# A change to a kernel

A Trainium2 kernel in raw Bass. Each change is traced through the code before it is run; then its result is given, and at the end why.

## The inputs

The reference program's inputs, by name, type and shape:

~~~text
L0_attn_x: float32 [4, 1024, 128]
L0_attn_wq: float32 [128, 128]
L0_attn_wk: float32 [128, 128]
L0_attn_wv: float32 [128, 128]
L0_attn_wo: float32 [128, 128]
L0_attn_bo: float32 [128]
L0_attn_cw1: float32 [16, 32, 1]
L0_attn_cb1: float32 [16, 32]
L0_attn_cw2: float32 [16, 32, 32]
L0_attn_cb2: float32 [16, 32]
L0_attn_cw3: float32 [16, 1, 32]
L0_attn_cb3: float32 [16, 1]
L0_ffn_router_w: float32 [8, 128]
L0_ffn_w1: float32 [8, 128, 512]
L0_ffn_b1: float32 [8, 512]
L0_ffn_w2: float32 [8, 512, 128]
L0_ffn_b2: float32 [8, 128]
L1_attn_Wqkv: float32 [384, 128]
L1_attn_Wout: float32 [128, 128]
L1_attn_alpha: float32 [16, 4]
L1_attn_beta: float32 [16, 4]
L1_ffn_Wqkv: float32 [6, 128, 3072]
L1_ffn_q_scale: float32 [6, 64]
L1_ffn_k_scale: float32 [6, 64]
L1_ffn_Wo: float32 [6, 1024, 128]
L1_ffn_ln_g: float32 [6, 128]
L1_ffn_ln_b: float32 [6, 128]
L1_ffn_W1: float32 [6, 128, 682]
L1_ffn_b1: float32 [6, 682]
L1_ffn_W2: float32 [6, 341, 128]
L1_ffn_b2: float32 [6, 128]
~~~

## The kernel

This version passes the check below. Parts that the changes do not touch are left out, as marked.

~~~python
from contextlib import ExitStack, contextmanager
import numpy as np
import concourse.bass as bass
from concourse import mybir
F32 = mybir.dt.float32
BF16 = mybir.dt.bfloat16
I32 = mybir.dt.int32
ALU = mybir.AluOpType
ACT = mybir.ActivationFunctionType
AX = mybir.AxisListType
P = 128
D = 128
BATCH = 4
SEQ = 1024
NT = BATCH * SEQ // P
TB = SEQ // P
# ... lines 17 to 19 left out
    def sem(name):
        taken.append(nc.alloc_semaphore(name=f"{prefix}_{name}"))
        return taken[-1]
# ... lines 23 to 27 left out
def layernorm_rows(nc, name, src, dst, const, residual=False, first=None, last=None, park=None):
    with ExitStack() as ctx:
        sem = ctx.enter_context(stage_semaphores(nc, name))
# ... lines 31 to 34 left out
        part = ctx.enter_context(nc.sbuf_tensor(f"{name}_part", [P, TB, D], F32))
# ... lines 36 to 81 left out
def local_attention_stage(nc, y_all, const, dram):
    H, DH, WIN = 16, 8, 7
    PAD = WIN // 2
    WH = WIN * H
    with ExitStack() as ctx:
        def sb(name, shape, dt=F32):
            return ctx.enter_context(nc.sbuf_tensor("a_" + name, shape, dt))
        sem = ctx.enter_context(stage_semaphores(nc, "a"))
        ident = const["ident"]
        w_qkv = sb("w_qkv", [P, 3, D])
# ... lines 92 to 98 left out
        qt = sb("qt", [P, SEQ])
        kt = sb("kt", [P, SEQ + 2 * PAD])
# ... lines 101 to 106 left out
        rec = sb("rec", [P, TB, H])
# ... lines 108 to 130 left out
        sc_ready, sub_ready, exp_ready, fw_ready, fw_turned, fwt_ready, spread_done, out_done, stored = (
            sem(s) for s in ("sc_ready", "sub_ready", "exp_ready", "fw_ready", "fw_turned", "fwt_ready", "spread_done", "out_done", "stored"))
# ... lines 133 to 290 left out
def experts_stage(nc, y_all, const, dram):
    E, HID = 8, 512
    CAP = max(1, int(SEQ * 2.0 / E) + 1)
    HC = HID // P
    with ExitStack() as ctx:
        def sb(name, shape, dt=F32):
            return ctx.enter_context(nc.sbuf_tensor("b_" + name, shape, dt))
        sem = ctx.enter_context(stage_semaphores(nc, "b"))
        ident = const["ident"]
        router = sb("router", [P, E])
        ones = sb("ones", [P, P])
        before = sb("before", [P, P])
# ... lines 303 to 314 left out
        count = sb("count", [P, BATCH * E])
# ... lines 316 to 326 left out
        part = sb("part", [P, TB, D])
        ph = [ctx.enter_context(nc.psum_tensor(f"b_ph{k}", [P, 512], F32)) for k in range(4)]
        py = [ctx.enter_context(nc.psum_tensor(f"b_py{k}", [P, 4, D], F32)) for k in range(2)]
        pm = [ctx.enter_context(nc.psum_tensor(f"b_pm{k}", [P, 512], F32)) for k in range(2)]
        c_in, ones_ready, xin_ready, turned, xt_ready, routed, logit_ready = (
            sem(s) for s in ("c_in", "ones_ready", "xin_ready", "turned", "xt_ready", "routed", "logit_ready"))
# ... lines 333 to 342 left out
        with nc.Block() as block:
            @block.sync
            def _(eng):
                eng.dma_start(router[:, :], dram["b_router"]).then_inc(c_in, 16)
                eng.dma_start(before[:, :], dram["b_before"]).then_inc(c_in, 16)
                def step(b, e, m, u, n):
                    eng.wait_ge(expert_used, n * 2)
                    one = bass.ds(e, 1)
# ... lines 351 to 357 left out
            def _(eng):
# ... lines 359 to 364 left out
            def _(eng):
# ... lines 366 to 373 left out
                for n in range(NT):
                    mm = eng.matmul(ph[0][:, n * E:(n + 1) * E], xt[:, n * P:(n + 1) * P], router[:, :], start=True, stop=True,
                                    skip_group_check=True)
# ... lines 377 to 405 left out
            def _(eng):
# ... lines 407 to 425 left out
            def _(eng):
# ... lines 427 to 446 left out
                rows = score[:].rearrange("p b e t -> p (b e) t")
# ... lines 448 to 465 left out
                eng.tensor_reduce(count[:, :], above[:], AX.X, ALU.add).then_inc(count_ready, 1)
# ... lines 467 to 487 left out
                def step(b, e, m, u, n):
                    eng.wait_ge(w_in[u], (n + 1) * (16 * W_DMAS))
                    for half in range(2):
                        tiles = slice(4 * half, 4 * half + 4)
                        eng.wait_ge(y_done, m * 2 + half + 1)
                        eng.tensor_tensor(part[:, tiles, :], py[half][:], b2[u][:, :].unsqueeze(1).broadcast_to((P, 4, D)), ALU.add).then_inc(part_done, 1)
                        eng.drain()
                        gate = gates[:, bass.ds(m, 1), tiles].rearrange("p a t -> p (a t)").unsqueeze(2).broadcast_to((P, 4, D))
                        eng.tensor_tensor(part[:, tiles, :], part[:, tiles, :], gate, ALU.mult)
                        eng.drain()
                        rows_out = y_all[:, bass.ds(b * TB + 4 * half, 4), :]
                        eng.tensor_tensor(rows_out, rows_out, part[:, tiles, :], ALU.add)
                        eng.drain()
                    eng.sem_inc(expert_used, 1)
                pairs(eng, step)
def fourier_attention_stage(nc, y_all, const, dram):
    H, DH = 16, 8
    GROUP = 4
    Q_PART = (0, 0, 1, 0, 1, 2)
    K_PART = (0, 1, 0, 2, 1, 0)
    ROWS = 8 * len(Q_PART)
    FEAT = 2 * ROWS
    with ExitStack() as ctx:
        def sb(name, shape, dt=F32):
            return ctx.enter_context(nc.sbuf_tensor("c_" + name, shape, dt))
        sem = ctx.enter_context(stage_semaphores(nc, "c"))
        ident = const["ident"]
        ident_b = sb("ident_b", [P, P], BF16)
        mask_q = sb("mask_q", [P, P], BF16)
        mask_k = sb("mask_k", [P, P], BF16)
        w_qkv = sb("w_qkv", [P, 3, D])
        w_out = sb("w_out", [P, D])
        place = sb("place", [12, P])
        basis = sb("basis", [12, SEQ])
        xin = sb("xin", [P, TB, D])
        xt = sb("xt", [P, SEQ])
        qf = sb("qf", [P, SEQ])
        kf = sb("kf", [P, SEQ])
        qparts = sb("qparts", [P, 3, SEQ], BF16)
# ... lines 527 to 533 stand in the diff
        negm = sb("negm", [P, GROUP * TB])
        mrest = sb("mrest", [GROUP * TB, P])
        mrow = sb("mrow", [GROUP * TB, 2, P], BF16)
        ots = sb("ots", [P, 2, 512])
        rec = sb("rec", [P, 4, GROUP])
        on = sb("on", [P, TB, D])
# ... lines 540 to 548 stand in the diff
            d = 4 * blk
            return full + [[(d, 0, 512, 0, True)], [(d + 1, 128, 384, 0, True), (d + 3, 384, 128, 384, True)],
                           [(d + 2, 256, 256, 0, True)]]
        S2 = [(blk, hh, c, k == 0) for blk in range(2) for hh in range(GROUP) for k, c in enumerate(chunks(blk))]
        N1, N2 = GROUP * len(S1), len(S2)
# ... lines 554 to 559 stand in the diff
            sem(s) for s in ("xin_ready", "turned", "xt_ready", "qkv_done", "qkv_ready", "hi_ready"))
        s1_ready, mx_done, negm_ready, m_turned, m_ready, m_out, m_in = (
            sem(s) for s in ("s1_ready", "mx_done", "negm_ready", "m_turned", "m_ready", "m_out", "m_in"))
        vg_ready, s2_ready, exp_done, pv_done, o_read, o_turned, on_ready = (
            sem(s) for s in ("vg_ready", "s2_ready", "exp_done", "pv_done", "o_read", "o_turned", "on_ready"))
# ... lines 565 to 623 stand in the diff
                    mm.then_inc(turned, 1)
                    eng.wait_ge(xt_ready, b + 1)
                    for k in range(2):
# ... lines 627 to 693 stand in the diff
                    mm.then_inc(on_turned, 1)
                    eng.wait_ge(ont_ready, b + 1)
                    for t in range(TB):
                        mm = eng.matmul(ps[:, 2 + t // 4, (t % 4) * P:(t % 4 + 1) * P], ont[:, t * P:(t + 1) * P], w_out[:, :],
# ... lines 698 to 703 stand in the diff
            def _(eng):
                eng.wait_ge(f_done, 1)
                eng.activation(kf[:, :], flat(ps[:, 0:2, :]), ACT.Copy).then_inc(f_ready, 1)
# ... lines 707 to 713 stand in the diff
                        eng.wait_ge(qkv_done, 3 * b + k + 1)
                        if k == 0:
                            eng.wait_ge(parts_ready, b + 1)
                            eng.wait_ge(out_dram_done, b * 32 + 16)
                        eng.activation(dst[:, :], flat(ps[:, 2 + 2 * k:4 + 2 * k, :]), ACT.Copy,
                                       scale=(float(DH) ** -0.5 if k == 0 else 1.0)).then_inc(qkv_ready, 1)
                        eng.drain()
# ... lines 721 to 799 stand in the diff
    FF = int(D * 4 * 2 / 3)
    FFC = [(0, 128), (128, 128), (256, FF - 256)]
    TB = SEQ // P
    TILES = LAYERS * NT
    FFO = [(2,) + FFC[2], (0,) + FFC[0], (1,) + FFC[1]]
    FB = 2 * P
    with ExitStack() as ctx:
        def sb(name, shape, dt=F32):
            return ctx.enter_context(nc.sbuf_tensor("d_" + name, shape, dt))
        sem = ctx.enter_context(stage_semaphores(nc, "d"))
        ident, neg_half = const["ident"], const["neg_half"]
        y_all = token_rows(y_store)
# ... lines 812 to 820 left out
        qk_scale_rows = sb("qk_scale_rows", [P, 2, 2, DH])
        rot = sb("rot", [P, 2, 2, 2, TB, DH])
        mask = sb("mask", [P, TB, 2 * WIN], BF16)
        ident_b = sb("ident_b", [P, P], BF16)
# ... lines 825 to 829 left out
        qk_raw = sb("qk_raw", [P, 2, HEADS, DH])
        qk_sq = sb("qk_sq", [P, 2, HEADS, DH])
# ... lines 832 to 838 left out
        qt = sb("qt", [P, 8, P])
        kt = sb("kt", [P, 8, WIN + P])
# ... lines 841 to 858 left out
        def bank(b):
            return pair[b // 2][:, b % 2, :]
        QK_AT = ((2, 0, 3, 6), (6, 4, 5, 1))
        TURN_AT = ((7, 0, 5, 4), (7, 6, 5, 7))
        V_AT = ((2, 0), (1, 4))
        SP = [pair[k][:].rearrange("p o (j c) -> p o j c", c=2 * WIN) for k in (2, 1)]
# ... lines 865 to 867 left out
        zeroed, begun, begun_act, begun_dve, ended, ended_act, ended_dve, tmp_act, tmp_dve = (
            sem(s) for s in ("zeroed", "begun", "begun_act", "begun_dve", "ended", "ended_act", "ended_dve", "tmp_act", "tmp_dve"))
        tab_in, weights_in, rot_in, rot_ready = sem("tab_in"), sem("weights_in"), sem("rot_in"), sem("rot_ready")
        passed, kcarry = sem("passed"), sem("kcarry")
# ... lines 872 to 890 left out
        def run(eng, slot, layer_start=None, half_way=None):
# ... lines 892 to 915 left out
        with nc.Block() as block:
            @block.sync
            def _(eng):
                for dst, src in ((mask, "d_mask"), (ident_b, "ident_b"), (center, "d_center"), (keep, "d_keep"), (mean_col, "d_mean_col")):
                    eng.dma_start(dst[:], dram[src]).then_inc(tab_in, 16)
                def load(layer, par):
                    one, to = bass.ds(layer, 1), bass.ds(par, 1)
# ... lines 923 to 933 left out
                def load_w2(l):
                    one = bass.ds(l, 1)
# ... lines 936 to 942 left out
                def slot(n, u, f):
                    if f:
# ... lines 945 to 950 left out
                        for w in range(4):
                            r = slice(32 * w, 32 * w + 32)
                            eng.dma_start(band[u][r, w, :, :], own_t[r, :, :]).then_inc(band_ready, 16)
                            to = band[u][32 * w - 32:32 * w, w, :, :] if w else band_prev[u][96:128, :, :]
# ... lines 955 to 991 left out
            def _(eng):
                eng.wait_ge(tab_in, 80)
                for g in range(8):
# ... lines 995 to 997 left out
                    got = bank(g % 4)
# ... lines 999 to 1194 left out
            def _(eng):
# ... lines 1196 to 1206 left out
                def slot(n, u, k, live):
                    p = u
                    a, s, f, g = live(0), live(1), live(2), live(3)
                    odd, late = u == 1 and live(5), u == 1 and live(7)
# ... lines 1211 to 1223 left out
                    def turned(c):
# ... lines 1225 to 1229 left out
                        src = bank(TURN_AT[u][c]).rearrange("p (j t) -> p j t", t=P)
# ... lines 1231 to 1307 left out
            def _(eng):
                eng.memset(ones[:, :], 1.0)
                eng.memset(xs[64:128, 0:4 * (SEQ + 1)].rearrange("p (b c) -> p b c", b=4)[:, :, 0:1], 0.0)
                for g in range(8):
                    eng.wait_ge(begun, g + 1)
                    got = bank(g % 4)
# ... lines 1314 to 1328 left out
                def slot(n, u, k, live):
# ... lines 1330 to 1352 left out
                    def rotated():
# ... lines 1354 to 1359 left out
                        heads = qk_part[1 - p][:].rearrange("p a h d -> p (a h) d")
                        eng.tensor_tensor(heads, heads, rnorm[:, :].unsqueeze(2).broadcast_to((P, 2 * HEADS, DH)),
                                          ALU.mult).then_inc(rope_ready, 1)
                    def centred():
                        eng.wait_ge(s_ready, n)
                        if g:
                            eng.wait_ge(blocks_ready, n - 2)
                        scored = SP[u].rearrange("p o j k -> p (o j) k")
                        eng.tensor_reduce(smax[:], scored, AX.X, ALU.max)
                        eng.drain()
                        eng.tensor_tensor(probs[1 - p][:], scored, smax[:, :].unsqueeze(2).broadcast_to((P, HEADS, 2 * WIN)),
                                          ALU.subtract).then_inc(sub_ready, 1)
                    if a:
                        par, i = eng.snap(parity(n)), eng.snap(n % TB)
                    def total():
# ... lines 1375 to 1379 left out
                        eng.reciprocal(prec[:], psum_row[:]).then_inc(rec_ready, 1)
                    def gated():
                        par_f = eng.snap(parity(n - 7))
                        for at, (c, lo, w) in enumerate(FFO):
# ... lines 1384 to 1386 left out
                            eng.scalar_tensor_tensor(out=hid[0:w, c, :], in0=bank(W1_AT[c])[0:w, FB:2 * FB],
                                                     scalar=b1[0:w, bass.ds(par_f, 1), c:c + 1].rearrange("p l c -> p (l c)"), in1=gate[0:w, c, :],
                                                     op0=ALU.add, op1=ALU.mult).then_inc(hid_ready, 1)
                    def second_residual():
                        par_f, at = eng.snap(parity(n - 8)), eng.snap(column(n - 8))
                        eng.wait_ge(w2_ready, k - 3)
                        for r, up in halves:
                            mm = eng.scalar_tensor_tensor(out=xs[r, bass.ds(at + up, FB)], in0=bank(W2_AT)[r, 0:FB],
                                                          scalar=b2[r, bass.ds(par_f, 1), :].rearrange("p l c -> p (l c)"),
                                                          in1=x1s[r, bass.ds(at + up, FB)], op0=ALU.add, op1=ALU.add)
                        mm.then_inc(x2_ready, 1)
                    def normalised():
# ... lines 1399 to 1401 left out
                        eng.tensor_tensor(xn[:, :], cx[:, :], bank(BC_AT)[:, 0:FB], ALU.mult)
                        eng.drain()
                        gb = ln_gb[:, bass.ds(par_f, 1), :].rearrange("p l c -> p (l c)")
                        eng.tensor_scalar(xn[:, :], xn[:, :], gb[:, 0:1], gb[:, 1:2], ALU.mult, ALU.add).then_inc(xn_ready, 1)
                    def first_residual():
                        at = eng.snap(column(n - 5))
                        eng.wait_ge(wo_ready, k - 1)
                        for r, up in halves:
                            mm = eng.tensor_tensor(x1s[r, bass.ds(at + up, FB)], xs[r, bass.ds(at + up, FB)], bank(WO_AT)[r, 0:FB], ALU.add)
                        mm.then_inc(x1_ready, 1)
                    if s:
                        rotated()
                    if u == 0:
                        if live(6):
                            eng.wait_ge(var_done, k - 2)
                            eng.tensor_scalar(var_eps[:, :], bank(VAR_AT)[:, 0:2], 1e-5, None, ALU.add).then_inc(ve_ready, 1)
                        if a:
                            cosine(0)
                        if live(8):
                            second_residual()
                        if f:
                            total()
                        if a:
# ... lines 1425 to 1434 stand in the diff
                        if f:
                            total()
                        if live(7):
                            gated()
                        if f:
                            blocks()
                        if live(5):
                            first_residual()
# ... lines 1443 to 1452 stand in the diff
                        eng.wait_ge(ended, g - 1)
                    at = (g // 2) * (SEQ + 1) + (g % 2) * 512 + 1
                    eng.tensor_copy(qk_part[g % 2][64:128].rearrange("p a h d -> p (a h d)")[:, 0:512], xs[64:128, at:at + 512]).then_inc(tmp_dve, 1)
                    if g % 2 == 1:
                        eng.wait_ge(ended, g + 1)
                        eng.tensor_copy(y_all[:, 4 * g:4 * g + 4, :], bank(1).rearrange("p (t d) -> p t d", d=D)).then_inc(ended_dve, 1)
                eng.wait_ge(ended_dve, 4)
            @block.gpsimd
            def _(eng):
                for z in (v_prev[0][:, :], v_prev[1][:, :], kt[:, :, 0:WIN], band[0][:], band[1][:]):
                    eng.memset(z, 0.0)
                eng.drain().then_inc(zeroed, 1)
                def layer_start(l):
                    eng.wait_ge(rot_ready, l + 1)
                    eng.sem_inc(passed, 1)
                def slot(n, u, k, live):
                    a, s, f = live(0), live(1), live(2)
                    even = u == 0 and live(6)
                    if even:
# ... lines 1472 to 1474 left out
                        eng.tensor_tensor(rstd_diag[:], ident[:, :].unsqueeze(1).broadcast_to((P, 2, P)), rstd[:, :].unsqueeze(2).broadcast_to((P, 2, P)),
                                          ALU.mult).then_inc(diag_ready, 1)
                    def normalise():
                        eng.wait_ge(rec_ready, n - 1)
                        eng.tensor_tensor(probs[u][:], probs[u][:], prec[:, :].unsqueeze(2).broadcast_to((P, HEADS, 2 * WIN)),
                                          ALU.mult).then_inc(pn_ready, 1)
# ... lines 1481 to 1503 left out
def build(nc, dram, out):
    with ExitStack() as ctx:
        def sb(name, shape, dt=F32):
            return ctx.enter_context(nc.sbuf_tensor(name, shape, dt))
        x_store = sb("x_all", [P, NT * D + BATCH])
        y_store = sb("y_all", [P, NT * D + BATCH])
        x_all, y_all = token_rows(x_store), token_rows(y_store)
        x_parked = nc.dram_tensor("x_parked", (P, NT * D), F32, kind="Internal").ap()
        const = {"ident": sb("ident", [P, P]), "neg_half": sb("neg_half", [P, 64])}
        made = ctx.enter_context(nc.semaphore("made"))
        with nc.Block() as block:
            @block.sync
            def _(eng):
                eng.dma_start(const["ident"][:, :], dram["ident"]).then_inc(made, 16)
                eng.wait_ge(made, 16)
            @block.gpsimd
            def _(eng):
# ... lines 1521 to 1533 left out
def tables():
# ... lines 1535 to 1546 left out
    for which, s in enumerate((scale, np.float32(1.0) / scale)):
# ... lines 1548 to 1569 left out
    parts = []
    for _ in range(3):
# ... lines 1572 to 1579 left out
def kernel(**inputs):
# ... lines 1581 to 1604 left out
    place = np.zeros((3, 4, 16, 2, 4), np.float32)
# ... lines 1606 to 1613 left out
    dram, ins = {}, {}
    for name in used:
        a = np.ascontiguousarray(arrays[name])
        ins["in_" + name] = a
        dram[name] = nc.dram_tensor("in_" + name, a.shape, mybir.dt.from_np(a.dtype), kind="ExternalInput").ap()
# ... lines 1619 to 1621 left out
~~~

## The check

Each version is built for the chip and then run in the instruction-level simulator with its race detector on. The run must end, and the outputs must be finite and agree with the reference within bounds. A version can fail by a data race, a semaphore race, a deadlock, NaN or inf, wrong values, a read of memory that it has not written, or a refusal by the build. The simulator fills memory that was never written with NaN and refuses most reads of bytes that still belong to an earlier tile.

## Change 1, to the kernel above

~~~diff
--- before.py
+++ after.py
@@ -527,7 +527,7 @@
         kparts = sb("kparts", [P, 3, SEQ], BF16)
         qp = sb("qp", [FEAT + 2, H, SEQ], BF16)
         kp = sb("kp", [FEAT + 2, H, SEQ], BF16)
-        ve = sb("ve", [P, TB, H, DH + 1])
+        ve = sb("ve", [P, 2, TB, H, DH + 1])
         vg = sb("vg", [P, TB, GROUP, 32])
         pt = [sb(f"pt{k}", [P, 512]) for k in range(4)]
         mx = sb("mx", [P, GROUP, TB, 2])
@@ -540,9 +540,10 @@
         ont = sb("ont", [P, SEQ])
         ps = ctx.enter_context(nc.psum_tensor("c_ps", [P, 8, 512], F32))
         S1B, S2B, OB, MB = (0, 1), (2, 3, 4, 5), 6, 7
-        q_dram = nc.dram_tensor("c_q_scratch", (3, P, SEQ), BF16, kind="Internal").ap()
+        q_dram = nc.dram_tensor("c_q_scratch", (BATCH, 3, P, SEQ), BF16, kind="Internal").ap()
         m_dram = nc.dram_tensor("c_m_scratch", (2, GROUP * TB, P), BF16, kind="Internal").ap()
-        k_dram = nc.dram_tensor("c_k_scratch", (3, P, SEQ), BF16, kind="Internal").ap()
+        k_dram = nc.dram_tensor("c_k_scratch", (BATCH, 3, P, SEQ), BF16, kind="Internal").ap()
+        f_dram = nc.dram_tensor("c_f_scratch", (3, P, SEQ), BF16, kind="Internal").ap()
         S1 = [(qt, k0, min(512, (qt + 1) * P - k0), (qt + 1) * P - k0 <= 512) for qt in range(TB) for k0 in range(0, (qt + 1) * P, 512)]
         def chunks(blk):
             full = [[(kt, 0, 512, 0, False)] for kt in range(4 * blk)]
@@ -554,6 +555,8 @@
         HALF = sum(1 for s in S2 if s[0] == 0)
         LAG = 2
         assert N1 % 2 == 0 and N2 % 4 == 0
+        NG = H // GROUP
+        first_in = sem("first_in")
         c_in, zeroed, f_done, f_ready, parts_ready, out_dram_done, placed = (
             sem(s) for s in ("c_in", "zeroed", "f_done", "f_ready", "parts_ready", "out_dram_done", "placed"))
         xin_ready, turned, xt_ready, qkv_done, qkv_ready, hi_ready = (
@@ -565,59 +568,104 @@
         on_turned, ont_ready, out_done, batch_done = (
             sem(s) for s in ("on_turned", "ont_ready", "out_done", "batch_done"))
         PARTS = len(Q_PART)
-        def groups(eng, b, body):
-            NG = H // GROUP
-            body(None, b * NG - 1, True)
+        PLACED = 16 * 2 * PARTS
+        def batches(eng, prepare, body, finish):
+            prepare(0)
+            body(None, 0, -1, True)
+            with eng.Fori(0, BATCH - 1) as b:
+                prepare(b + 1)
+                with eng.Fori(0, NG) as g:
+                    body(g, b, b * NG + g, True)
+                finish(b)
             with eng.Fori(0, NG - 1) as g:
-                body(g, b * NG + g, True)
-            body(NG - 1, b * NG + NG - 1, False)
+                body(g, BATCH - 1, (BATCH - 1) * NG + g, True)
+            body(NG - 1, BATCH - 1, BATCH * NG - 1, False)
+            finish(BATCH - 1)
         with nc.Block() as block:
             @block.sync
             def _(eng):
-                for dst, src in ((ident_b, "ident_b"), (mask_q, "c_mask_q"), (mask_k, "c_mask_k"), (w_qkv, "c_w_qkv"),
-                                 (w_out, "c_w_out"), (place, "c_place"), (basis, "c_basis")):
+                for dst, src in ((place, "c_place"), (basis, "c_basis"), (w_qkv, "c_w_qkv")):
+                    eng.dma_start(dst[:], dram[src]).then_inc(first_in, 16)
+                for dst, src in ((ident_b, "ident_b"), (mask_q, "c_mask_q"), (mask_k, "c_mask_k"), (w_out, "c_w_out")):
                     eng.dma_start(dst[:], dram[src]).then_inc(c_in, 16)
                 for r in range(PARTS):
                     eng.dma_start(qp[ROWS + 8 * r:ROWS + 8 * r + 8, :, :],
                                   dram["c_query_basis"][Q_PART[r]].unsqueeze(1).broadcast_to((8, H, SEQ))).then_inc(c_in, 16)
                 eng.dma_start(kp[FEAT:FEAT + 2, :, :], dram["c_ones"]).then_inc(c_in, 16)
                 eng.wait_ge(parts_ready, 1)
-                eng.dma_start(k_dram.rearrange("r p t -> p r t"), kparts[:]).then_inc(out_dram_done, 16)
+                eng.dma_start(f_dram.rearrange("r p t -> p r t"), kparts[:]).then_inc(out_dram_done, 16)
                 eng.wait_ge(out_dram_done, 16)
                 for r in range(PARTS):
                     eng.dma_start(kp[ROWS + 8 * r:ROWS + 8 * r + 8, :, :],
-                                  k_dram[K_PART[r]].rearrange("(h d) t -> d h t", d=DH)).then_inc(placed, 16)
+                                  f_dram[K_PART[r]].rearrange("(h d) t -> d h t", d=DH)).then_inc(placed, 16)
                 eng.wait_ge(placed, 16 * PARTS)
-                with eng.Fori(0, BATCH) as b:
+                def one(x, b):
+                    return x[bass.ds(b, 1)].rearrange("l r p t -> (l r) p t")
+                def keep_parts(b):
                     eng.wait_ge(parts_ready, b + 2)
-                    eng.wait_ge(out_done, b)
-                    eng.dma_start(q_dram.rearrange("r p t -> p r t"), qparts[:]).then_inc(out_dram_done, 16)
-                    eng.dma_start(k_dram.rearrange("r p t -> p r t"), kparts[:]).then_inc(out_dram_done, 16)
-                    eng.wait_ge(out_dram_done, b * 32 + 48)
+                    eng.dma_start(one(q_dram, b).rearrange("r p t -> p r t"), qparts[:]).then_inc(out_dram_done, 16)
+                    eng.dma_start(one(k_dram, b).rearrange("r p t -> p r t"), kparts[:]).then_inc(out_dram_done, 16)
+                def place_parts(b, g, heads=GROUP):
                     for r in range(PARTS):
-                        eng.dma_start(qp[8 * r:8 * r + 8, :, :], q_dram[Q_PART[r]].rearrange("(h d) t -> d h t", d=DH)).then_inc(placed, 16)
-                        eng.dma_start(kp[8 * r:8 * r + 8, :, :], k_dram[K_PART[r]].rearrange("(h d) t -> d h t", d=DH)).then_inc(placed, 16)
-                    with eng.Fori(0, H // GROUP) as g:
-                        eng.wait_ge(m_ready, b * (H // GROUP) + g + 1)
-                        eng.dma_start(m_dram.rearrange("r k q -> k r q"), mrow[:]).then_inc(m_out, 16)
-                        eng.wait_ge(m_out, (b * (H // GROUP) + g + 1) * 16)
-                        eng.dma_start(qp[FEAT:FEAT + 2, bass.ds(g * GROUP, GROUP), :],
-                                      m_dram.rearrange("r (h t) q -> r h (t q)", h=GROUP)).then_inc(m_in, 16)
-                eng.wait_ge(m_in, 16 * BATCH * (H // GROUP))
-            CONSTS = 7 + PARTS + 1
+                        for to, src, part in ((qp, q_dram, Q_PART[r]), (kp, k_dram, K_PART[r])):
+                            rows = src[bass.ds(b, 1), part, :, :].rearrange("l p t -> (l p) t").rearrange("(h d) t -> d h t", d=DH)
+                            eng.dma_start(to[8 * r:8 * r + 8, bass.ds(g * GROUP, GROUP), :],
+                                          rows[:, bass.ds(g * GROUP, GROUP), :]).then_inc(placed, 16)
+                def place_maxima(g, G):
+                    eng.wait_ge(m_ready, G + 1)
+                    eng.dma_start(m_dram.rearrange("r k q -> k r q"), mrow[:]).then_inc(m_out, 16)
+                    eng.wait_ge(m_out, (G + 1) * 16)
+                    eng.dma_start(qp[FEAT:FEAT + 2, bass.ds(g * GROUP, GROUP), :],
+                                  m_dram.rearrange("r (h t) q -> r h (t q)", h=GROUP)).then_inc(m_in, 16)
+                keep_parts(0)
+                eng.wait_ge(out_dram_done, 48)
+                for g in range(NG):
+                    place_parts(0, g)
+                place_maxima(0, 0)
+                with eng.Fori(0, BATCH - 1) as b:
+                    keep_parts(b + 1)
+                    with eng.Fori(1, NG) as g:
+                        place_maxima(g, b * NG + g)
+                        eng.wait_ge(out_dram_done, b * 32 + 80)
+                        eng.wait_ge(s2_ready, (b * NG + g) * N2)
+                        place_parts(b + 1, g - 1)
+                    place_maxima(0, b * NG + NG)
+                    eng.wait_ge(s2_ready, (b * NG + NG) * N2)
+                    place_parts(b + 1, NG - 1)
+                with eng.Fori(1, NG) as g:
+                    place_maxima(g, (BATCH - 1) * NG + g)
+                eng.wait_ge(m_in, 16 * BATCH * NG)
+                eng.wait_ge(placed, 16 * PARTS + PLACED * BATCH * NG)
+            CONSTS = 4 + PARTS + 1
             @block.gpsimd
             def _(eng):
                 eng.memset(vg[:], 0.0)
                 eng.memset(ve[:], 1.0)
                 eng.drain().then_inc(zeroed, 1)
+                def split(parts, full, count):
+                    eng.wait_ge(hi_ready, count)
+                    for k in (1, 2):
+                        eng.tensor_tensor(full[:, :], full[:, :], parts[:, k - 1, :], ALU.subtract)
+                        eng.drain()
+                        eng.tensor_copy(parts[:, k, :], full[:, :])
+                        eng.drain()
+                def prepare(b):
+                    split(qparts, qf, 2 * b + 2)
+                    split(kparts, kf, 2 * b + 3)
+                    eng.sem_inc(parts_ready, 1)
+                split(kparts, kf, 1)
+                eng.sem_inc(parts_ready, 1)
+                prepare(0)
+                with eng.Fori(1, BATCH) as b:
+                    prepare(b)
             @block.tensor
             def _(eng):
-                eng.wait_ge(c_in, 16 * CONSTS)
+                eng.wait_ge(first_in, 48)
                 for s in range(2):
                     mm = eng.matmul(ps[:, s, :], place[:, :], basis[:, s * 512:(s + 1) * 512], start=True, stop=True)
                 mm.then_inc(f_done, 1)
                 eng.wait_ge(f_ready, 1)
-                with eng.Fori(0, BATCH) as b:
+                def prepare(b):
                     eng.wait_ge(xin_ready, b + 1)
                     for t in range(TB):
                         mm = eng.transpose(ps[:, t // 4, (t % 4) * P:(t % 4 + 1) * P], xin[:, t, :], ident[:, :])
@@ -627,67 +675,72 @@
                         for s in range(2):
                             mm = eng.matmul(ps[:, 2 + 2 * k + s, :], w_qkv[:, k, :], xt[:, s * 512:(s + 1) * 512], start=True, stop=True)
                         mm.then_inc(qkv_done, 1)
+                    if not isinstance(b, int):
+                        eng.wait_ge(m_ready, b * NG - NG + 1)
                     for t in range(TB):
                         mm = eng.matmul(ps[:, 6 + t // 4, (t % 4) * P:(t % 4 + 1) * P], xt[:, t * P:(t + 1) * P], w_qkv[:, 2, :],
                                         start=True, stop=True, skip_group_check=True)
                     mm.then_inc(qkv_done, 1)
                     eng.wait_ge(qkv_ready, 3 * b + 3)
-                    eng.wait_ge(placed, (b + 1) * (16 * 2 * PARTS) + 16 * PARTS)
-                    def body(g, G, maxima):
-                        live = g is not None
-                        for c in range(max(N1 if maxima else 0, N2 + LAG if live else 0)):
-                            if maxima and c < N1:
-                                hh, (qt, k0, nk, diag) = c // len(S1), S1[c % len(S1)]
-                                head = (0 if g is None else (g + 1) * GROUP) + hh
-                                bank = S1B[c % 2]
-                                if c >= 2:
-                                    eng.wait_ge(mx_done, (G + 1) * N1 + c - 1)
+                    if isinstance(b, int):
+                        eng.wait_ge(c_in, 16 * CONSTS)
+                def body(g, b, G, maxima):
+                    live = g is not None
+                    if maxima:
+                        eng.wait_ge(placed, (G + 2) * PLACED + 16 * PARTS)
+                    for c in range(max(N1 if maxima else 0, N2 + LAG if live else 0)):
+                        if maxima and c < N1:
+                            hh, (qt, k0, nk, diag) = c // len(S1), S1[c % len(S1)]
+                            head = (0 if g is None else ((g + 1) % NG) * GROUP) + hh
+                            bank = S1B[c % 2]
+                            if c >= 2:
+                                eng.wait_ge(mx_done, (G + 1) * N1 + c - 1)
+                            if diag:
+                                eng.matmul(ps[:, bank, nk - P:nk], ident_b[:, :], mask_q[:, :], start=True, stop=False, skip_group_check=True)
+                            eng.matmul(ps[:, bank, 0:nk], qp[0:FEAT, bass.ds(head, 1), qt * P:(qt + 1) * P].rearrange("p a q -> p (a q)"),
+                                       kp[0:FEAT, bass.ds(head, 1), k0:k0 + nk].rearrange("p a q -> p (a q)"),
+                                       start=not diag, stop=True, skip_group_check=True).then_inc(s1_ready, 1)
+                        if live and c < N2:
+                            blk, hh, segs, _ = S2[c]
+                            bank = S2B[c % 4]
+                            if c == 0:
+                                eng.wait_ge(m_in, (G + 1) * 16)
+                            if c >= 4:
+                                eng.wait_ge(exp_done, G * N2 + c - 3)
+                            for k, (kt, q0, nq, col, diag) in enumerate(segs):
                                 if diag:
-                                    eng.matmul(ps[:, bank, nk - P:nk], ident_b[:, :], mask_q[:, :], start=True, stop=False, skip_group_check=True)
-                                eng.matmul(ps[:, bank, 0:nk], qp[0:FEAT, bass.ds(head, 1), qt * P:(qt + 1) * P].rearrange("p a q -> p (a q)"),
-                                           kp[0:FEAT, bass.ds(head, 1), k0:k0 + nk].rearrange("p a q -> p (a q)"),
-                                           start=not diag, stop=True, skip_group_check=True).then_inc(s1_ready, 1)
-                            if live and c < N2:
-                                blk, hh, segs, _ = S2[c]
-                                bank = S2B[c % 4]
-                                if c == 0:
-                                    eng.wait_ge(m_in, (G + 1) * 16)
-                                if c >= 4:
-                                    eng.wait_ge(exp_done, G * N2 + c - 3)
-                                for k, (kt, q0, nq, col, diag) in enumerate(segs):
-                                    if diag:
-                                        eng.matmul(ps[:, bank, col:col + P], ident_b[:, :], mask_k[:, :], start=(k == 0), stop=False, skip_group_check=True)
-                                    head = bass.ds(g * GROUP + hh, 1)
-                                    mm = eng.matmul(ps[:, bank, col:col + nq], kp[:, head, kt * P:(kt + 1) * P].rearrange("p a q -> p (a q)"),
-                                                    qp[:, head, blk * 512 + q0:blk * 512 + q0 + nq].rearrange("p a q -> p (a q)"),
-                                                    start=not diag, stop=True, skip_group_check=True)
-                                mm.then_inc(s2_ready, 1)
-                            if live and c >= LAG and c - LAG < N2:
-                                j = c - LAG
-                                blk, hh, segs, opens = S2[j]
-                                eng.wait_ge(exp_done, G * N2 + j + 1)
-                                if j == 0:
-                                    eng.wait_ge(vg_ready, G + 1)
-                                if j == HALF:
-                                    eng.wait_ge(o_read, 2 * G + 1)
-                                for k, (kt, q0, nq, col, diag) in enumerate(segs):
-                                    mm = eng.matmul(ps[32 * hh:32 * hh + 32, OB, q0:q0 + nq], vg[:, kt, hh, :], pt[j % 4][:, col:col + nq],
-                                                    start=(opens and k == 0), stop=True, skip_group_check=True, tile_position=(0, 32 * hh))
-                                mm.then_inc(pv_done, 1)
+                                    eng.matmul(ps[:, bank, col:col + P], ident_b[:, :], mask_k[:, :], start=(k == 0), stop=False, skip_group_check=True)
+                                head = bass.ds(g * GROUP + hh, 1)
+                                mm = eng.matmul(ps[:, bank, col:col + nq], kp[:, head, kt * P:(kt + 1) * P].rearrange("p a q -> p (a q)"),
+                                                qp[:, head, blk * 512 + q0:blk * 512 + q0 + nq].rearrange("p a q -> p (a q)"),
+                                                start=not diag, stop=True, skip_group_check=True)
+                            mm.then_inc(s2_ready, 1)
+                        if live and c >= LAG and c - LAG < N2:
+                            j = c - LAG
+                            blk, hh, segs, opens = S2[j]
+                            eng.wait_ge(exp_done, G * N2 + j + 1)
+                            if j == 0:
+                                eng.wait_ge(vg_ready, G + 1)
+                            if j == HALF:
+                                eng.wait_ge(o_read, 2 * G + 1)
+                            for k, (kt, q0, nq, col, diag) in enumerate(segs):
+                                mm = eng.matmul(ps[32 * hh:32 * hh + 32, OB, q0:q0 + nq], vg[:, kt, hh, :], pt[j % 4][:, col:col + nq],
+                                                start=(opens and k == 0), stop=True, skip_group_check=True, tile_position=(0, 32 * hh))
+                            mm.then_inc(pv_done, 1)
+                    if live:
+                        for blk in range(2):
+                            eng.wait_ge(o_read, 2 * G + blk + 1)
+                            if blk:
+                                eng.wait_ge(on_ready, 2 * G + 1)
+                            for t in range(4):
+                                mm = eng.transpose(ps[:, MB, t * P:(t + 1) * P], ots[:, blk, t * P:(t + 1) * P], ident[:, :])
+                            mm.then_inc(o_turned, 1)
+                    if maxima:
+                        eng.wait_ge(negm_ready, G + 2)
                         if live:
-                            for blk in range(2):
-                                eng.wait_ge(o_read, 2 * G + blk + 1)
-                                if blk:
-                                    eng.wait_ge(on_ready, 2 * G + 1)
-                                for t in range(4):
-                                    mm = eng.transpose(ps[:, MB, t * P:(t + 1) * P], ots[:, blk, t * P:(t + 1) * P], ident[:, :])
-                                mm.then_inc(o_turned, 1)
-                        if maxima:
-                            eng.wait_ge(negm_ready, G + 2)
-                            if live:
-                                eng.wait_ge(on_ready, 2 * G + 2)
-                            eng.transpose(ps[0:GROUP * TB, MB, 0:P], negm[:, :], ident[:, :]).then_inc(m_turned, 1)
-                    groups(eng, b, body)
+                            eng.wait_ge(on_ready, 2 * G + 2)
+                        eng.transpose(ps[0:GROUP * TB, MB, 0:P], negm[:, :], ident[:, :]).then_inc(m_turned, 1)
+                def finish(b):
                     eng.wait_ge(on_ready, (b + 1) * 8)
                     for t in range(TB):
                         mm = eng.transpose(ps[:, t // 4, (t % 4) * P:(t % 4 + 1) * P], on[:, t, :], ident[:, :])
@@ -698,6 +751,7 @@
                                         start=True, stop=True, skip_group_check=True)
                     mm.then_inc(out_done, 1)
                     eng.wait_ge(batch_done, b + 1)
+                batches(eng, prepare, body, finish)
             def flat(x):
                 return x.rearrange("p a b -> p (a b)")
             @block.scalar
@@ -707,7 +761,7 @@
                 eng.drain()
                 eng.activation(kparts[:, 0, :], kf[:, :], ACT.Copy).then_inc(hi_ready, 1)
                 eng.wait_ge(zeroed, 1)
-                with eng.Fori(0, BATCH) as b:
+                def prepare(b):
                     eng.wait_ge(turned, b + 1)
                     eng.activation(xt[:, :], flat(ps[:, 0:2, :]), ACT.Copy).then_inc(xt_ready, 1)
                     for k, (dst, parts) in enumerate(((qf, qparts), (kf, kparts))):
@@ -721,79 +775,72 @@
                         eng.activation(parts[:, 0, :], dst[:, :], ACT.Copy).then_inc(hi_ready, 1)
                     eng.wait_ge(qkv_done, 3 * b + 3)
                     for s in range(2):
-                        eng.activation(ve[:, 4 * s:4 * s + 4, :, 0:DH].rearrange("p t h d -> p (t h) d"),
-                                       ps[:, 6 + s, :].rearrange("p (t d) -> p t d", d=DH), ACT.Copy)
+                        to = ve[:, bass.ds(b % 2, 1), 4 * s:4 * s + 4, :, 0:DH].rearrange("p l t h d -> p (l t h) d")
+                        eng.activation(to, ps[:, 6 + s, :].rearrange("p (t d) -> p t d", d=DH), ACT.Copy)
                     eng.drain().then_inc(qkv_ready, 1)
-                    def body(g, G, maxima):
-                        if g is not None:
-                            eng.wait_ge(pv_done, G * N2)
-                            eng.activation(vg[:, :, :, 0:DH + 1].rearrange("p t h d -> p t h d"),
-                                           ve[:, :, bass.ds(g * GROUP, GROUP), :], ACT.Copy).then_inc(vg_ready, 1)
-                            for c in range(N2):
-                                width = sum(s[2] for s in S2[c][2])
-                                eng.wait_ge(s2_ready, G * N2 + c + 1)
-                                if c >= 4:
-                                    eng.wait_ge(pv_done, G * N2 + c - 3)
-                                eng.activation(pt[c % 4][:, 0:width], ps[:, S2B[c % 4], 0:width], ACT.Exp).then_inc(exp_done, 1)
-                    groups(eng, b, body)
+                def body(g, b, G, maxima):
+                    if g is not None:
+                        eng.wait_ge(pv_done, G * N2)
+                        eng.activation(vg[:, :, :, 0:DH + 1].rearrange("p t h d -> p t h d"),
+                                       ve[:, bass.ds(b % 2, 1), :, bass.ds(g * GROUP, GROUP), :].rearrange("p l t h d -> p (l t) h d"), ACT.Copy).then_inc(vg_ready, 1)
+                        for c in range(N2):
+                            width = sum(s[2] for s in S2[c][2])
+                            eng.wait_ge(s2_ready, G * N2 + c + 1)
+                            if c >= 4:
+                                eng.wait_ge(pv_done, G * N2 + c - 3)
+                            eng.activation(pt[c % 4][:, 0:width], ps[:, S2B[c % 4], 0:width], ACT.Exp).then_inc(exp_done, 1)
+                def finish(b):
                     eng.wait_ge(on_turned, b + 1)
                     eng.activation(ont[:, :], flat(ps[:, 0:2, :]), ACT.Copy).then_inc(ont_ready, 1)
+                batches(eng, prepare, body, finish)
             @block.vector
             def _(eng):
-                def split(parts, full, count):
-                    eng.wait_ge(hi_ready, count)
-                    for k in (1, 2):
-                        eng.tensor_tensor(full[:, :], full[:, :], parts[:, k - 1, :], ALU.subtract)
-                        eng.drain()
-                        eng.tensor_copy(parts[:, k, :], full[:, :])
-                        eng.drain()
-                split(kparts, kf, 1)
-                eng.sem_inc(parts_ready, 1)
-                with eng.Fori(0, BATCH) as b:
+                def prepare(b):
                     rows = y_all[:, bass.ds(b * TB, TB), :]
+                    if not isinstance(b, int):
+                        eng.wait_ge(turned, b)
                     eng.tensor_copy(xin[:], rows).then_inc(xin_ready, 1)
-                    split(qparts, qf, 2 * b + 2)
-                    split(kparts, kf, 2 * b + 3)
-                    eng.sem_inc(parts_ready, 1)
-                    def body(g, G, maxima):
-                        live = g is not None
-                        for c in range(max(N1 if maxima else 0, N2 + LAG if live else 0)):
-                            if maxima and c < N1:
-                                hh, (qt, k0, nk, diag) = c // len(S1), S1[c % len(S1)]
-                                eng.wait_ge(s1_ready, (G + 1) * N1 + c + 1)
-                                eng.tensor_reduce(mx[:, hh, qt, k0 // 512:k0 // 512 + 1], ps[:, S1B[c % 2], 0:nk], AX.X, ALU.max).then_inc(mx_done, 1)
-                            if live and c in (HALF + LAG - 1, N2 + LAG - 1):
-                                blk = int(c > HALF + LAG)
-                                eng.wait_ge(pv_done, G * N2 + (HALF, N2)[blk])
-                                eng.tensor_copy(ots[:, blk, :], ps[:, OB, :]).then_inc(o_read, 1)
+                def body(g, b, G, maxima):
+                    live = g is not None
+                    for c in range(max(N1 if maxima else 0, N2 + LAG if live else 0)):
+                        if maxima and c < N1:
+                            hh, (qt, k0, nk, diag) = c // len(S1), S1[c % len(S1)]
+                            eng.wait_ge(s1_ready, (G + 1) * N1 + c + 1)
+                            eng.tensor_reduce(mx[:, hh, qt, k0 // 512:k0 // 512 + 1], ps[:, S1B[c % 2], 0:nk], AX.X, ALU.max).then_inc(mx_done, 1)
+                        if live and c in (HALF + LAG - 1, N2 + LAG - 1):
+                            blk = int(c > HALF + LAG)
+                            eng.wait_ge(pv_done, G * N2 + (HALF, N2)[blk])
+                            eng.tensor_copy(ots[:, blk, :], ps[:, OB, :]).then_inc(o_read, 1)
+                    if live:
+                        for blk in range(2):
+                            eng.wait_ge(o_turned, 2 * G + blk + 1)
+                            got = ps[:, MB, :].rearrange("p (t h d) -> p t h d", t=4, d=32)
+                            eng.reciprocal(rec[:], got[:, :, :, DH])
+                            eng.drain()
+                            eng.tensor_tensor(on[:, 4 * blk:4 * blk + 4, bass.ds(g * GROUP * DH, GROUP * DH)].rearrange("p t (h d) -> p t h d", d=DH),
+                                              got[:, :, :, 0:DH], rec[:].unsqueeze(3).broadcast_to((P, 4, GROUP, DH)), ALU.mult)
+                            eng.drain().then_inc(on_ready, 1)
+                    if maxima:
+                        eng.drain()
+                        late = mx[:, :, 4:TB, :]
+                        eng.tensor_tensor(late[:, :, :, 0], late[:, :, :, 0], late[:, :, :, 1], ALU.max)
+                        eng.drain()
+                        eng.tensor_scalar(negm[:, :].rearrange("p (h t) -> p h t", t=TB), mx[:, :, :, 0], -1.0, None, ALU.mult).then_inc(negm_ready, 1)
+                        eng.wait_ge(m_turned, G + 2)
+                        turned_m = ps[0:GROUP * TB, MB, 0:P]
                         if live:
-                            for blk in range(2):
-                                eng.wait_ge(o_turned, 2 * G + blk + 1)
-                                got = ps[:, MB, :].rearrange("p (t h d) -> p t h d", t=4, d=32)
-                                eng.reciprocal(rec[:], got[:, :, :, DH])
-                                eng.drain()
-                                eng.tensor_tensor(on[:, 4 * blk:4 * blk + 4, bass.ds(g * GROUP * DH, GROUP * DH)].rearrange("p t (h d) -> p t h d", d=DH),
-                                                  got[:, :, :, 0:DH], rec[:].unsqueeze(3).broadcast_to((P, 4, GROUP, DH)), ALU.mult)
-                                eng.drain().then_inc(on_ready, 1)
-                        if maxima:
-                            eng.drain()
-                            late = mx[:, :, 4:TB, :]
-                            eng.tensor_tensor(late[:, :, :, 0], late[:, :, :, 0], late[:, :, :, 1], ALU.max)
-                            eng.drain()
-                            eng.tensor_scalar(negm[:, :].rearrange("p (h t) -> p h t", t=TB), mx[:, :, :, 0], -1.0, None, ALU.mult).then_inc(negm_ready, 1)
-                            eng.wait_ge(m_turned, G + 2)
-                            turned_m = ps[0:GROUP * TB, MB, 0:P]
-                            if live:
-                                eng.wait_ge(m_in, (G + 1) * 16)
-                            eng.tensor_copy(mrow[:, 0, :], turned_m)
-                            eng.drain()
-                            eng.tensor_tensor(mrest[:, :], turned_m, mrow[:, 0, :], ALU.subtract)
-                            eng.drain()
-                            eng.tensor_copy(mrow[:, 1, :], mrest[:, :]).then_inc(m_ready, 1)
-                    groups(eng, b, body)
+                            eng.wait_ge(m_in, (G + 1) * 16)
+                        eng.tensor_copy(mrow[:, 0, :], turned_m)
+                        eng.drain()
+                        eng.tensor_tensor(mrest[:, :], turned_m, mrow[:, 0, :], ALU.subtract)
+                        eng.drain()
+                        eng.tensor_copy(mrow[:, 1, :], mrest[:, :]).then_inc(m_ready, 1)
+                def finish(b):
+                    rows = y_all[:, bass.ds(b * TB, TB), :]
                     eng.wait_ge(out_done, b + 1)
                     eng.tensor_scalar(rows, ps[:, 2:4, :].rearrange("p a (t d) -> p (a t) d", d=D), 1.0, None, ALU.mult)
                     eng.drain().then_inc(batch_done, 1)
+                batches(eng, prepare, body, finish)
 def local_transformer_stage(nc, y_store, x_store, const, dram, x_parked):
     LAYERS, HEADS, DH, WIN = 6, 16, 64, 32
     INNER = HEADS * DH
@@ -1425,10 +1472,10 @@
                             squares()
                         if live(6):
                             normalised()
+                        if s:
+                            centred()
                         if a:
                             cosine(1).then_inc(cos_done, 1)
-                        if s:
-                            centred()
                         if f:
                             blocks()
                     else:
@@ -1443,10 +1490,10 @@
                         if a:
                             squares()
                             cosine(0)
+                        if s:
+                            centred()
                         if a:
                             cosine(1).then_inc(cos_done, 1)
-                        if s:
-                            centred()
                 run(eng, slot, layer_start, tables)
                 for g in range(8):
                     if g >= 2:
~~~

### Trace

1. The diff in order.
- `ve` gains a parity axis.
- `q_dram` and `k_dram` gain a batch axis, and `f_dram` is new.
- `first_in` and `PLACED` are new, and `NG` moves out of `groups` to the stage. `groups` becomes `batches`, with `prepare`, `body` and `finish`.
- sync: constants are split over `first_in` and `c_in`. `place_parts` copies a four-head group into `qp` and `kp` and counts on `placed`. `place_maxima` uses `m_out` and `m_in`.
- gpsimd takes over `split`.
- tensor: new waits on `m_ready`, `c_in` and `placed`.
- scalar: `ve` is indexed by `b % 2`.
- vector: a wait on `turned` is added.
- Transformer stage: `centred()` moves before `cosine(1)` in both slots.

2. Shapes and space. `ve` was 8·16·9·4 = 4608 bytes per partition and becomes 9216. The growth is 4.5 KiB. The memset fills both halves with 1.0, so column DH holds the ones under either parity. ACT waits for `zeroed` before its first write. The `vg` copy reads the same parity that `prepare(b)` wrote, and `prepare(b+1)` writes the other one. Before parity 0 is reused at b=2, ACT has run all of batch 0's copies and `finish(0)`, whose `on_turned` wait follows them. That access closes.

3. Constants. `first_in` gets three increments of 16 and tensor waits for 48, the total. `c_in` gets 4 + 6 + 1 = 11 and tensor waits 176, also the total, before the first S1 matmul. The `place`, `basis` and `w_qkv` reads lie behind 48. No partial count is used here.

4. gpsimd `split`. Its operands `qf`, `kf`, `qparts` and `kparts` are all in SBUF, so the engine may read them. Counts: `hi_ready` 1 releases the Fourier keys. `prepare(0)` takes 2 and 3, and `prepare(3)` takes 8 and 9. `parts_ready` reaches 1, then b+2. ACT overwrites `qf` only after `parts_ready >= b+1` and `out_dram_done >= b*32+16`. For b=1 that is 2 and 48, when 16 + 32 is everything issued. Draining operations separate the dependent gpsimd steps, and each core keeps its own partitions.

5. Could `out_dram_done` be met early? sync waits 48 after `keep_parts(0)`, the total of 16 + 32. In the loop, `b*32+80` at b=0 is 16 + 64, at b=2 it is 144 = 16 + 128. Each is a full total. DRAM copies are per batch, so an older reader is not overwritten.

6. Tensor `prepare(b+1)` against PSUM. After `body(None, 0, -1)`, `prepare(1)` transposes into banks 0 and 1. `negm_ready >= 1` shows that vector consumed those maxima. Banks 6 and 7 take V after `m_ready >= b*NG-NG+1`, which is 1 for prepare(1) and 9 for prepare(3). The matching `body` calls G=-1 and G=7 raise `m_ready` to exactly G+2 = 1 and 9, after vector read bank 7. Banks 2 to 5 are free after `batch_done` or, at the first trip, after `qkv_ready >= 3`. These close.

7. Deadlock. sync at b=0 waits `parts_ready >= 3`, needing only prepare(1) on all engines, which precedes the groups. `place_maxima(1, 1)` needs `m_ready >= 2`, from body G=0, which needs `placed` for group 1, issued at the start. Then `s2_ready >= N2` needs `m_in >= 16`, from `place_maxima(0, 0)`, already issued. body G=3 needs group 4, issued after G=0's scores. At the last trip, b=2, `place_parts(3, 3)` follows `s2_ready >= 12*N2`, and body G=14 waits for it. No cycle appears.

8. Overwrites of `qp` and `kp`. `place_parts(b+1, g-1)` follows `s2_ready >= (b*NG+g)*N2`, so group G = 4b+g-1 has finished S2, and its S1 came one body earlier. The heads are those of that group. Thus the write after read is ordered. `place_maxima` writes rows FEAT and up, which S1's `qp[0:FEAT]` does not read.

9. Now the read after write: does `placed` show that a given group has landed? sync runs

`for g in range(NG): place_parts(0, g)`

with nothing between. Each call issues 12 DMAs of 16, so `PLACED` = 192. After the 96 for the Fourier rows (awaited), 48 DMAs can be in flight on one semaphore, with a final value of 96 + 4·192 = 864. Tensor's first body has G=-1 and waits for `(G + 2) * PLACED + 16 * PARTS` = 288.

10. Can 288 be reached with a group-0 copy unfinished? The 192 increments may come from any of the 48 DMAs. The Trainium skill's DMA page says completion is not FIFO per issuing engine and that two DMAs in flight sharing a semaphore can satisfy an earlier wait through the later one's partial increments. Here each destination has 8 partitions, so its slowest dimension allows at most 8 engines; on HWDGE the other increments of the 16 are posted at once, without waiting for data. Increments of groups 1 to 3 can therefore fill the count to 288 while rows of group 0 are missing. The S1 matmul reads `qp[0:FEAT, head 0]` right after.

11. Does another wait cover it? `m_in` comes after S1. `c_in` covers other rows. `out_dram_done` covers the DRAM source only. Before the change tensor waited for `(b + 1) * 192 + 96`, the total issued so far, so no later increment existed. The new waits at G=0 and 1, for 480 and 672, are partial counts as well. Steadily, while body G waits for group G+1, groups up to G+3 may be issued, so the ambiguity recurs through batches 1 to 3.

12. `centred()` ahead of `cosine(1)`: the two use different printed buffers, and `s_ready` is waited inside `centred`. The bodies of `cosine` and the tensor side are left out, so nothing further follows.

13. Weighing. Slot reuse, parity, PSUM banks and progress close. The fault that stands is the wait on `placed`, which increments of later groups' copies can meet, and it is met already at the first body. The associated reads of `qp` and `kp` would be unordered too, but the wait itself is the first thing at issue. The forecast is a semaphore race; the remaining doubt is whether the detector treats DMAs of one queue as completing in order.

Verdict before the run: it fails with a semaphore race (chance of passing: 25 in 100).

### Result

The version failed with a semaphore race.

~~~text
SemaphoreRace: PE (I-2457) waits for semaphore $108 c_placed >= 288, which can be met by SP (I-2094) (incremented it to 16), SP (I-2095) (incremented it to 32), SP (I-2096) (incremented it to 48), SP (I-2097) (incremented it to 64), SP (I-2098) (incremented it to 80), SP (I-2099) (incremented it to 96), SP (I-2105) (incremented it to 112), SP (I-2106) (incremented it to 128), SP (I-2107) (incremented it to 144), SP (I-2108) (incremented it to 160), SP (I-2109) (incremented it to 176), SP (I-2110) (incremented it to 192), SP (I-2111) (incremented it to 208), SP (I-2112) (incremented it to 224), SP (I-2113) (incremented it to 240), SP (I-2114) (incremented it to 256), SP (I-2115) (incremented it to 272), SP (I-2116) (incremented it to 288) and also by SP (I-2094) (incremented it to 16), SP (I-2095) (incremented it to 32), SP (I-2096) (incremented it to 48), SP (I-2097) (incremented it to 6
~~~

## Trying a fix

Steps 9 to 11 found this fault: PE (I-2457) is the first body's wait for `c_placed` >= 288, and SP (I-2094) onward are the Fourier and placement copies. The message is cut inside its second list. A repair can order each group's increments after the preceding total, with a wait inside `place_parts`.

~~~diff
--- before.py
+++ after.py
@@ -607,4 +607,5 @@
                     eng.dma_start(one(k_dram, b).rearrange("r p t -> p r t"), kparts[:]).then_inc(out_dram_done, 16)
                 def place_parts(b, g, heads=GROUP):
+                    eng.wait_ge(placed, (b * NG + g) * PLACED + 16 * PARTS)
                     for r in range(PARTS):
                         for to, src, part in ((qp, q_dram, Q_PART[r]), (kp, k_dram, K_PART[r])):
~~~

Group j is now issued only after 96 + 192·j, the total of everything before it, so each tensor wait counts increments that precede all later ones. The first call waits for 96, already reached. The new wait depends only on copies already issued, so it adds no cycle, and the final total stays 3168. `m_in`, `m_out` and `out_dram_done` recount as full totals. The moved `centred()` may still hide a second fault behind left-out lines. Chance of passing: 77 in 100.

The patched version passed the check.

The run confirms that the one wait in `place_parts` removes the reported race and that no second fault shows in the check; the patched version was not run on a chip. The patch cures the fault: each group's copies follow the full count before them. It gives up the overlap between one group's copies and the next's. A semaphore for each of the four head groups would be another place to mend.

## Why change 1 failed

A count on a shared semaphore names no particular DMA while DMAs that the wait does not count can be in flight beside those it counts; the rule is from the Trainium skill's DMA page. Before change 1, sync's `eng.wait_ge(out_done, b)` held back the next batch's copies, so the total that PE awaited had no later increment beside it. A chip could be harmed too (not run): with k at 8, two groups issued give 96 + 24·8 = 288 before any of their data lands.

The trace in hindsight. The failure forecast was right. Steps 9 to 11 decided it, and they hold: the wait at the first body is a partial count, later ones are too, and no other wait covers the rows. Step 12 rested on a guess: "the two use different printed buffers" speaks of `cosine`, whose body is left out; the moved `centred()` stayed in the patched version, which passed. Step 13's doubt, whether the detector takes one queue's DMAs in order, is settled for their increments on this shared semaphore: it does not. The unordered `qp` and `kp` reads named there are the same fault's consequence; in the patched version the wait for 288 covers group 0's rows.

To carry over. When a change splits one full-count DMA wait into per-group waits on the same semaphore, check that no later group's DMA can be issued before the earlier group's count has been reached.
